# A change to a kernel

A Trainium2 kernel in raw Bass. Each change is traced through the code before it is run; then its result is given, and at the end why.

## The kernel

This version passes the check below. Parts that the changes do not touch are left out, as marked.

~~~python
from contextlib import ExitStack
import numpy as np
import concourse.bass as bass
from concourse import mybir
ALU=mybir.AluOpType; ACT=mybir.ActivationFunctionType; AX=mybir.AxisListType
F32=mybir.dt.float32; I32=mybir.dt.int32; U32=mybir.dt.uint32; BF16=mybir.dt.bfloat16
P=128; D=64; M=16384; NT=M//P; EPS=1e-5
HALVES=[(0,slice(0,D)),(1,slice(D,P))]
GI=16
AI=32
T=256; C=64; NC=T//C; LANES=2; ITERS=64//2//LANES
DECAY=-0.6065306597126334
PE_STEPS="xg h0 proj glin vtok zz ss BKt At gtk bon G1 G2 L p2 x2 p4 x4 p8 x8 EE MKV E2 Z0 Z1 W W1T Sp0 O0 U1 Sp1 O1 U2 Sp2 O2 U3 O3 yT wo".split()
# ... lines 14 to 23 stand in the diff
NE=262144; EC=NE//P
RC=EC
CW=64; NCH=RC//CW; NB=3; FPC=2
OOB=float(1<<20)
BIG=1e30
ROW=24
KBIAS=0x20000000
LOC=11; XL=7
class Lane:
    def __init__(self,banks,pe,act,dve,first):
        self.ps=banks; self.pe=pe; self.act=act; self.dve=dve; self.first=first
def merge_at(j,half):
    start=sum(14+i for i in range(1,j))
    return (start+1+(half*(1+j)))%2
def network():
    steps=[("x",1<<b,1<<lv if lv<LOC else 0) for lv in range(1,LOC+1) for b in range(lv-1,-1,-1)]
    for j in range(1,XL+1):
        steps+=[("sign",j,0),("move",2*j-1,0)]+[("x",16<<b,0) for b in range(j-1,-1,-1)]
# ... lines 42 to 48 stand in the diff
        sem=lambda n: ctx.enter_context(nc.semaphore(n))
        dram=lambda n,s,d=F32: nc.dram_tensor(n,s,d,kind="Internal").ap()
        xTd=dram("xT_d",(32*D,512)); tbl=dram("node_table",(M,ROW)); yd=dram("expert_out",(M,4*D))
        keys_d=dram("sorted_keys",(NE,)); sort_d=dram("sort_exchange",(NE,)); piv_d=dram("row_pivots",(P,RC//64)); first_d=dram("row_firsts",(P,))
        ep_d=dram("end_positions",(M+1,)); ad_e=dram("edge_dst_terms",(NE,4)); sums_d=dram("sums_sorted",(NE,ROW))
        H=sb("h_res",[P,NT,D]); ident=sb("ident",[P,P]); ones_f=sb("ones_f",[P,P])
        A0=0; C0=12164; D0=31620; TOTAL=42300; S0=TOTAL-2*RC
        arena=sb("arena",[P,TOTAL])
        def bump(off,end):
            at=[off]
            def take(shape,dt=F32):
                n=int(np.prod(shape)); n=n if dt!=BF16 else (n+1)//2
                v=arena[:,at[0]:at[0]+n]; at[0]+=n
                assert at[0]<=end,(at[0],end)
                if dt!=F32: v=v.bitcast(dt)
                if len(shape)==2: v=v.rearrange("p (a b) -> p a b",b=shape[1])
                if len(shape)==3: v=v.rearrange("p (a b c) -> p a b c",b=shape[1],c=shape[2])
                return v
            take.at=at
            return take
        PS=[pt(f"bank{k}",[P,512]) for k in range(8)]
        zero_b=sb("zero_b",[P,P],BF16); rowp_f=sb("rowp_f",[P,1]); rowp_i=sb("rowp_i",[P,1],I32); rowbase=sb("rowbase",[P,1])
        sgn_i=sb("sign_bits",[P,8],I32); sgn=sb("signs",[P,8]); sgm=sb("sign_changes",[P,8])
        thr=sb("node_thresholds",[P,NT],I32); frow=sb("row_firsts_all",[P,P]); piv=sb("pivots",[P,RC//64]); prevk=sb("previous_row_last",[P,1])
        r1=sb("search_a",[P,NT]); r2=sb("search_b",[P,NT]); r3=sb("search_c",[P,NT]); idx1=sb("pivot_row_idx",[P,NT],I32); idx2=sb("key_block_idx",[P,NT],I32)
# ... lines 74 to 82 stand in the diff
        s_sd=sem("sort_block_ready"); s_st=sem("sort_block_stored"); s_sl=sem("sort_block_loaded")
        s_ks=sem("keys_stored"); s_fr=sem("row_firsts_loaded"); s_i2=sem("search_indices_ready"); s_l2=sem("pivots_gathered"); s_l3=sem("blocks_gathered")
        s_eps=sem("end_positions_ready"); s_ep=sem("end_positions_stored"); s_epl=sem("start_positions_loaded"); s_zf=sem("zeros_for_terms_ready"); s_zs=sem("terms_zeroed")
        s_gi=sem("gather_indices_ready"); s_ads=sem("dst_terms_scattered"); s_adl=sem("dst_terms_loaded"); s_d0=sem("first_dst_gathered")
        s_gat=[sem(f"gathered_{k}") for k in range(NB)]; s_sum=sem("sums_ready"); s_sst=[sem(f"sums_stored_{k}") for k in range(NB)]
        s_xa=sem("exp_arguments_ready"); s_xd=sem("exp_done"); s_ct=sem("carry_ready"); s_cp=sem("carry_transposed"); s_ca=sem("carry_exp_arguments"); s_ce=sem("carry_exp_done")
        s_fg=sem("first_ends_gathered"); s_fw2=sem("first_ends_ready"); s_fs=sem("first_ends_scattered"); s_eg=[sem(f"ends_gathered_{g}") for g in range(NT//32)]
        s_na=sem("node_exp_arguments"); s_ne=sem("node_exp_done")
# ... lines 91 to 94 left out
        lora=front([2,P]); bg=front([D]); wo=front([2,D])
        cols=front([len(COLS)]); rows=front([5,D])
        onesblk=front([P])
        tab=front([2,2*D]); tm=front([2,D]); tst=front([4])
        embT=front([256])[0:D]; w1T=front([D])[0:D]; w2T=front([D])[0:D]; tb1=front([1])[0:D]; hT=front([256])[0:D]
# ... lines 100 to 103 left out
        s_tv=sem("table_variance")
        early=bump(front.at[0],S0); dst_i=early([EC],I32); src_i=early([EC],I32)
        L=[]
        for l in range(LANES):
            B=Lane(PS[4*l:4*l+4],sem(f"pe_step_{l}"),sem(f"act_step_{l}"),sem(f"dve_step_{l}"),1); L.append(B)
            B.ld=sem(f"tokens_loaded_{l}"); B.tk=front([512],I32)
# ... lines 110 to 119 left out
        s_w=sem("weights_loaded"); s_c=sem("masks_ready"); s_cb=sem("masks_copied"); s_prep=sem("weights_ready");
        s_t=sem("table_matmul"); s_ta=sem("table_act"); s_tt=sem("table_ready"); s_out=sem("out_stored"); s_z=sem("zeros_ready"); s_g=sem("pool_chain")
        col=lambda n: cols[:,COLS.index(n):COLS.index(n)+1]
        STEPS=dict(pe=PE_STEPS,act=ACT_STEPS,dve=DVE_STEPS)
        def mk(eng,me):
            def wait(l,i,*names):
                for e,st,sm in (("pe",PE_STEPS,L[l].pe),("act",ACT_STEPS,L[l].act),("dve",DVE_STEPS,L[l].dve)):
                    at=[st.index(nm.split(":")[1]) for nm in names if nm.split(":")[0]==e]
                    if at: eng.wait_ge(sm,i*len(st)+max(at)+(2 if e=="dve" else 1))
                if me=="pe": nc.tensor.ldweights(zero_b[:,:],tile_position=(0,0))
            return wait
        def c4(t): return t.rearrange("p (c t) -> p c t",c=4)
# ... lines 132 to 138 stand in the diff
        iot=sb("iota8",[P,8]); iot_i=sb("iota8_i",[P,8],I32); mk_i=sb("mask_iota",[P,2],I32); mkf=sb("mask_iota_f",[P,2])
        eps=sb("eps",[P,1])
        xn=bump(C0,D0)([NT,D])
        sq=bump(C0+8192,D0)([NT,D])
        lst=sb("ln_stat",[P,4,NT])
# ... lines 144 to 154 stand in the diff
            B.PT=take([4,P]); B.mx=take([8]); B.rs=take([8]); B.o=take([D]); B.oT=take([P])
        GL=lanes("gat",2,4,first=1); take=bump(C0+8192,D0)
        for B in GL:
            B.xs=take([4,D]); B.xT=take([512]); B.tm=take([4,16])
        YL=lanes("ffn1",2,4,first=1); take=bump(D0,D0+5130)
        for B in YL:
            B.xT=take([512]); B.hT=take([2,512]); B.ys=take([2,512])
        s_xst=[sem("xT_stored_0"),sem("xT_stored_1")]; s_tst=[sem("table_stored_0"),sem("table_stored_1")]
        s_xld=[sem("xT_loaded_0"),sem("xT_loaded_1")]; s_yst=[[sem(f"y{q}_stored_{l}") for l in range(2)] for q in range(2)]
        s_fw=sem("layer0_weights_loaded"); s_w2=sem("layer1_weights_loaded"); s_one=sem("ones_rows_ready")
        def need(eng,B,steps,i,*names,gate=False):
            for e,sm in (("pe",B.pe),("act",B.act),("dve",B.dve)):
                at=[steps[e].index(nm.split(":")[1]) for nm in names if nm.split(":")[0]==e]
                if at: eng.wait_ge(sm,i*len(steps[e])+max(at)+1+(B.first if e=="dve" else 0))
        def ended(eng,L,steps,iters):
            for B in L:
                for e,sm in (("pe",B.pe),("act",B.act),("dve",B.dve)):
                    eng.wait_ge(sm,iters*len(steps[e])+(B.first if e=="dve" else 0))
        def four(t): return t.rearrange("p (a b) -> p a b",a=4)
        fin=sb("final_rows",[P,3,16])
# ... lines 175 to 184 left out
        s_th=sem("gate_difference_ready"); s_tw=sem("gate_tanh_ready"); s_yl=[sem("y_loaded_0"),sem("y_loaded_1")]; s_yu=sem("y_used"); s_fn=sem("tokens_ready"); s_fv=sem("final_variance"); s_fl=sem("final_log"); s_fr2=sem("final_rstd")
        s_fin=sem("final_rows_loaded"); s_ya=sem("y_added")
# ... lines 187 to 192 left out
        def _(sp):
            sp.dma_start(dst_i, edges[1].rearrange("(p c) -> p c",p=P)).then_inc(s_ld,16)
            sp.dma_start(src_i, edges[0].rearrange("(p c) -> p c",p=P)).then_inc(s_ld,16)
            sp.dma_start(fin[:,:,:],fin_d).then_inc(s_fin,16)
# ... lines 197 to 211 left out
            with nc.allow_non_contiguous_dma(reason="one word per row"):
                sp.dma_start(first_d.unsqueeze(1),piv[:,0:1]).then_inc(s_ks,16)
            sp.dma_start(ep_d[0:1].unsqueeze(0),zrow[:,:]).then_inc(s_ep,16)
            sp.wait_ge(s_ks,48)
            sp.dma_start(frow[:,:],first_d.unsqueeze(0).broadcast_to((P,P))).then_inc(s_fr,16)
            with nc.allow_non_contiguous_dma(reason="one word per row"):
                sp.dma_start(prevk[1:P,:],keys2[0:P-1,RC-1:RC]).then_inc(s_fr,16)
# ... lines 219 to 227 stand in the diff
            with nc.allow_non_contiguous_dma(reason="node order"):
                sp.dma_start(ep_d[1:M+1].rearrange("(t q) -> q t",q=P),endp[:,:]).then_inc(s_ep,16)
                sp.wait_ge(s_ep,32)
                sp.dma_start(startp[:,:],ep_d[0:M].rearrange("(t q) -> q t",q=P)).then_inc(s_epl,16)
# ... lines 232 to 234 left out
            sp.dma_start(ad_e.rearrange("(p a b) f -> p a (b f)",p=P,a=16),zfill.unsqueeze(1).broadcast_to((P,16,512))).then_inc(s_zs,16)
            with sp.Fori(0,GI) as i:
                for l in range(2):
                    need(sp,GL[l],G_STEPS,i,"act:xTs")
                    sp.dma_start(x4[:,bass.ds(i*2+l,1),:],GL[l].xT[0:D].unsqueeze(1)).then_inc(s_xst[l],16)
                    need(sp,GL[l],G_STEPS,i,"dve:rd")
                    sp.dma_start(t4[:,bass.ds((i*2+l)*4,4),:],nodeG[:,bass.ds((i*2+l)*4,4),:]).then_inc(s_tst[l],16)
            ended(sp,GL,G_STEPS,GI)
            for l in range(2): sp.wait_ge(s_xst[l],16*GI); sp.wait_ge(s_tst[l],16*GI)
            def y_load(i):
                for l in range(2):
                    if i: need(sp,YL[l],Y_STEPS,i-1,"pe:h3")
                    sp.dma_start(YL[l].xT[0:D].unsqueeze(1),x4[:,i*2+l:i*2+l+1,:]).then_inc(s_xld[l],16)
            def y_store(i):
                for q in range(2):
                    for l in range(2):
                        need(sp,YL[l],Y_STEPS,i,f"dve:b{q}")
                        sp.dma_start(y4[:,(i*2+l)*4:(i*2+l)*4+4,q,:],four(YL[l].ys[:,q,:])).then_inc(s_yst[q][l],16)
            y_load(0)
            sp.wait_ge(s_ads,16*NT)
# ... lines 255 to 261 left out
            for q in range(2):
                for l in range(2): sp.wait_ge(s_yst[q][l],16*GI)
            yv=yd.rearrange("(n p) f -> p n f",p=P)
            def y_in(i,first):
                for b in range(2):
                    if not first: sp.wait_ge(s_yu,2*i+b-1)
                    sp.dma_start(yb[b],yv[:,bass.ds((i*2+b)*8,8),:]).then_inc(s_yl[b],16)
# ... lines 269 to 272 left out
            sp.dma_start(out.rearrange("(n p) f -> p n f",p=P), H[:,:,:]).then_inc(s_out,16)
            sp.wait_ge(s_out,16)
        @block.gpsimd
        def _(pool):
            G=nc.gpsimd; n=[0]
            def lk(ins):
                n[0]+=1; ins.then_inc(s_g,1); pool.wait_ge(s_g,n[0])
# ... lines 280 to 287 left out
            G.memset(ones_f[:,:],1.0).then_inc(s_mc,1)
            pool.wait_ge(s_mc,1)
            lk(G.memset(raw[:,:,:],0.0))
            lk(G.memset(graw[:,:,:],0.0)); lk(G.memset(wo[:,:,:],0.0)); G.memset(lora[:,:,:],0.0).then_inc(s_z,1)
# ... lines 292 to 307 left out
            G.memset(zfill,0.0).then_inc(s_zf,1)
            pool.wait_ge(s_i2,1)
            for t in range(NT):
                G.indirect_dma_start(out=land2[:,t,:],out_offset=None,in_=piv_d,in_offset=bass.IndirectOffsetOnAxis(ap=idx1[:,t:t+1],axis=0)).then_inc(s_l2,16)
            pool.wait_ge(s_i2,2)
            for t in range(NT):
                G.indirect_dma_start(out=land3[:,t,:],out_offset=None,in_=keysb,in_offset=bass.IndirectOffsetOnAxis(ap=idx2[:,t:t+1],axis=0)).then_inc(s_l3,16)
            pool.wait_ge(s_gi,1); pool.wait_ge(s_zs,16)
            for i in range(GI):
                for l in range(2):
                    need(pool,GL[l],G_STEPS,i,"dve:rd")
                    for t in range((i*2+l)*4,(i*2+l)*4+4):
                        G.indirect_dma_start(out=ad_e,out_offset=bass.IndirectOffsetOnAxis(ap=sidx[:,t:t+1],axis=0),
                            in_=nodeG[:,t,20:24],in_offset=None,bounds_check=NE-1,oob_is_err=False).then_inc(s_ads,16)
            ended(pool,GL,G_STEPS,GI)
            for l in range(2): pool.wait_ge(s_tst[l],16*GI)
            G.indirect_dma_start(out=dst0,out_offset=None,in_=tbl,in_offset=bass.IndirectOffsetOnAxis(ap=didx[:,0:1],axis=0)).then_inc(s_d0,16)
# ... lines 325 to 337 left out
        def _(pe):
            mm=lambda o,a,b,st=True,sp_=True: nc.tensor.matmul(o,a,b,start=st,stop=sp_,skip_group_check=True)
# ... lines 340 to 349 left out
            def it(i):
                def step(fn):
                    for l in range(LANES):
                        B=L[l]
                        r=fn(l,B,lambda *n: wait(l,i,*n))
                        r.then_inc(B.pe,1)
                def xg(l,B,w):
# ... lines 357 to 362 left out
                def h0(l,B,w):
# ... lines 364 to 368 left out
                def proj(l,B,w):
# ... lines 370 to 396 left out
                def each(o,a,b,l,B):
# ... lines 398 to 522 left out
                def wof(l,B,w):
                    w("act:yTs")
                    for t in range(2):
                        r=mm(B.ps[0][:,T+t*P:T+(t+1)*P],B.yT[:,t*P:(t+1)*P],wo[:,:,:].rearrange("p h d -> p (h d)"))
                    return r
                step(wof)
            idh=i64
# ... lines 530 to 567 stand in the diff
                    for B in AL:
                        need(pe,B,A_STEPS,i,*names)
                        fn(B).then_inc(B.pe,1)
                def xT(B):
                    pe.wait_ge(B.dve,i*len(A_STEPS["dve"])+1)
                    return mm(B.ps[0][0:D,0:P],B.xs,ident[:,:])
                step(xT,"act:xs")
                def qkv(B):
# ... lines 576 to 596 left out
            with pe.Fori(0,GI) as i:
                def step(fn,*names):
                    for B in GL:
                        need(pe,B,G_STEPS,i,*names)
                        fn(B).then_inc(B.pe,1)
                def xT(B):
                    for t in range(4): r=mm(B.ps[0][0:D,t*P:(t+1)*P],B.xs[:,t,:],ident[:,:])
                    return r
# ... lines 605 to 611 left out
                def h(e,B): return mm(B.ps[e%2][:,:],lw1[0:D,e,:],B.xT[0:D])
                def y(e,B):
                    for t in range(4): r=mm(four(B.ps[2+e//2][:,:])[:,t,(e%2)*D:(e%2+1)*D],B.hT[:,e%2,t*P:(t+1)*P],lw2[:,e,:])
                    return r
# ... lines 616 to 629 left out
            nc.tensor.transpose(PS[1][:,32:52],cM[0:20,0:P],ident[0:20,0:20]).then_inc(s_cp,1)
        @block.scalar
        def _(act):
            A=nc.scalar
            act.wait_ge(s_t,1)
            A.activation(hT[:,:],L[0].ps[0][0:D,0:256],ACT.Relu,bias=tb1[:,0:1]).then_inc(s_ta,1)
            for k in range(2):
# ... lines 637 to 639 left out
                A.activation(tst[:,0:2],tst[:,0:2],ACT.Exp,scale=-0.5).then_inc(s_ta,1)
# ... lines 641 to 643 left out
            for l in range(LANES): act.dma_start(L[l].tk[:,:],xr[l:l+1,:].broadcast_to((P,512))).then_inc(L[l].ld,16)
            def it(i):
                def step(fn,*need):
                    for l in range(LANES):
                        wait(l,i,*need)
                        fn(L[l]).then_inc(L[l].act,1)
                step(lambda B:A.copy(B.h0[:,:,:],B.ps[1][:,0:T].rearrange("p (c t) -> p c t",c=4)),"pe:h0")
                for l in range(LANES):
                    wait(l,i,"dve:oneh")
                    act.dma_start(L[l].tk[:,:],xr[bass.ds((i+1)*LANES+l,1),:].broadcast_to((P,512))).then_inc(L[l].ld,16)
# ... lines 654 to 690 left out
            def norm_act(k):
                for c in range(2):
                    h=slice(c*D,(c+1)*D)
                    nl[0]+=1; act.wait_ge(s_la,nl[0])
                    A.activation(sq[:,h,:],xn[:,h,:],ACT.Square).then_inc(s_lb,1)
                    nl[0]+=1; act.wait_ge(s_la,nl[0])
                    A.activation(lst[:,2,h],lst[:,1,h],ACT.Ln,scale=1.0/D,bias=eps[:,0:1]).then_inc(s_lc,1)
# ... lines 698 to 715 stand in the diff
                def step(fn,*names):
                    for l,B in enumerate(AL):
                        need(act,B,A_STEPS,i,*names)
                        fn(B,l).then_inc(B.act,1)
                def xs(B,l):
                    return A.copy(B.xs.unsqueeze(1),xn[:,bass.ds(i*4+l,1),:])
                step(xs)
# ... lines 723 to 731 left out
            def gat(i,first):
                def step(fn,*names):
                    for l,B in enumerate(GL):
                        need(act,B,G_STEPS,i,*names)
                        fn(B,l).then_inc(B.act,1)
                step(lambda B,l:A.copy(B.xs,xn[:,bass.ds((i*2+l)*4,4),:]))
                def xTs(B,l):
# ... lines 739 to 748 left out
            for j in range(NCH):
                for i in range(FPC*j,min(FPC*j+FPC,GI)):
                    for u in range(4):
                        for B in YL:
                            need(act,B,Y_STEPS,i,f"pe:h{u}")
                            A.activation(B.hT[:,u%2,:],B.ps[u%2][:,:],ACT.Gelu,bias=lb1[:,u:u+1]).then_inc(B.act,1)
# ... lines 755 to 760 left out
            for g in range(NG):
# ... lines 762 to 765 left out
                A.activation(F.st[:,2,:],F.st[:,1,:],ACT.Ln,scale=1.0/16,bias=eps[:,0:1]).then_inc(s_fl,1)
                act.wait_ge(s_fl,g+1)
                A.activation(F.st[:,3,:],F.st[:,2,:],ACT.Exp,scale=-0.5).then_inc(s_fr2,1)
                act.wait_ge(s_th,g+1)
                A.activation(F.dd,F.dd,ACT.Tanh,scale=0.5).then_inc(s_tw,1)
        @block.vector
        def _(dve):
            V=nc.vector; n=[0]
            def lk(ins):
                n[0]+=1; ins.then_inc(s_v,1); dve.wait_ge(s_v,n[0])
# ... lines 776 to 816 left out
            h0=tab[:,:,D:2*D]; xl=tab[:,:,0:D]
            lk(V.tensor_tensor(h0,L[0].ps[1][:,0:2*D].rearrange("p (v d) -> p v d",v=2),bc(0),ALU.add))
            def norm(dst,k):
                lk(V.tensor_reduce(tst[:,2:4],h0,AX.X,ALU.add))
                lk(V.tensor_scalar(tst[:,2:4],tst[:,2:4],1.0/D,None,ALU.mult))
                lk(V.tensor_tensor(dst,h0,tst[:,2:4].unsqueeze(2).broadcast_to((P,2,D)),ALU.subtract))
                lk(V.tensor_tensor(tm[:,:,:],dst,dst,ALU.mult))
                lk(V.tensor_reduce(tst[:,2:4],tm[:,:,:],AX.X,ALU.add))
                V.tensor_scalar(tst[:,2:4],tst[:,2:4],1.0/D,EPS,ALU.mult,ALU.add).then_inc(s_tv,1)
                dve.wait_ge(s_ta,3+2*k)
                lk(V.tensor_tensor(dst,dst,tst[:,0:2].unsqueeze(2).broadcast_to((P,2,D)),ALU.mult))
# ... lines 828 to 839 left out
            def exchange(d,up):
# ... lines 841 to 845 left out
                else:
                    x,y=(t.rearrange("p (g u b w d) -> p g u b w d",u=2,b=up//(2*d),w=2,d=d) for t in (x,y))
                    for u in range(2):
                        V.tensor_tensor(y[:,:,u,:,0,:],x[:,:,u,:,0,:],x[:,:,u,:,1,:],ALU.max if u else ALU.min)
                        last=V.tensor_tensor(y[:,:,u,:,1,:],x[:,:,u,:,0,:],x[:,:,u,:,1,:],ALU.min if u else ALU.max)
# ... lines 851 to 888 left out
            def it(i):
                def step(fn,*need):
                    for l in range(LANES):
                        wait(l,i,*need)
                        fn(L[l],l).then_inc(L[l].dve,1)
# ... lines 894 to 940 left out
                step(lambda B,l:V.tensor_tensor(H[:,bass.ds((i*LANES+l)*4,4),:].rearrange("p (h t) d -> p h t d",t=2),B.ps[0][:,T:2*T].rearrange("p (t h d) -> p h t d",t=2,h=2),B.h0[:,:,:].rearrange("p (h t) d -> p h t d",t=2),ALU.add),"pe:wo","act:h0s")
            for i in range(ITERS): it(i)
            while at[0]<SORT: sort_step()
            for l in range(LANES):
                dve.wait_ge(L[l].ld,16*(ITERS+1))
                dve.wait_ge(L[l].pe,ITERS*len(PE_STEPS)); dve.wait_ge(L[l].act,ITERS*len(ACT_STEPS)); dve.wait_ge(L[l].dve,ITERS*len(DVE_STEPS)+1)
            lk(V.memset(eps[:,:],EPS))
# ... lines 948 to 954 stand in the diff
                    V.scalar_tensor_tensor(out=dst[:,h,:],in0=row(0),scalar=-1.0/D,in1=src[:,h,:],op0=ALU.mult,op1=ALU.add).then_inc(s_la,1)
# ... lines 956 to 1012 stand in the diff
            lk(V.tensor_scalar(mk_i[:,0:1],mk_i[:,0:1],6,None,ALU.logical_shift_right))
            lk(V.tensor_copy(mkf[:,:],mk_i[:,:]))
            V.tensor_scalar(hmask,iot[:,:],mkf[:,1:2],None,ALU.is_equal)
            V.tensor_scalar(vmask,iot[:,0:2],mkf[:,0:1],None,ALU.is_equal)
            for B in AL:
                V.memset(B.xT[D:D+1],1.0); V.memset(B.oT[D:D+1],1.0)
# ... lines 1019 to 1023 left out
            def prepare(i):
                ki=K[0].bitcast(I32); kd=K[1].bitcast(I32)
                if i==13:
                    dve.wait_ge(s_l2,16*NT)
# ... lines 1028 to 1032 left out
                if i==24:
                    dve.wait_ge(s_l3,16*NT)
# ... lines 1035 to 1068 left out
            for i in range(AI):
                prepare(i)
                def step(fn,*names):
                    for l,B in enumerate(AL):
                        need(dve,B,A_STEPS,i,*names)
                        fn(B,l).then_inc(B.dve,1)
# ... lines 1075 to 1084 left out
                def hh(B,l):
                    v=H[:,bass.ds(i*4+l,1),:]
                    return V.tensor_tensor(v,v,B.ps[0][:,448:512].unsqueeze(1),ALU.add)
# ... lines 1088 to 1091 left out
            with dve.Fori(0,GI) as i:
                def step(fn,*names):
                    for l,B in enumerate(GL):
                        need(dve,B,G_STEPS,i,*names)
                        if not names[1:]: dve.wait_ge(B.dve,i*len(G_STEPS["dve"])+1)
                        fn(B,l).then_inc(B.dve,1)
# ... lines 1098 to 1106 left out
            def bias1(i):
                for q in range(2):
                    for l,B in enumerate(YL):
# ... lines 1110 to 1112 left out
                        V.tensor_tensor(v(B.ys[:,q,:]),v(B.ps[2+q][:,:]),b4(lb2[:,2*q:2*q+2,:].rearrange("p a b -> p (a b)")),ALU.add).then_inc(B.dve,1)
            head=lambda f: f//4 if f<16 else f-16
            for j in range(NCH):
# ... lines 1116 to 1120 left out
                for f in range(4):
                    last=V.tensor_tensor_scan(adx[:,cs,f],cont[:,cs],adx[:,cs,f],0.0 if j==0 else adx[:,c0-1,f:f+1],ALU.mult,ALU.add)
# ... lines 1123 to 1127 left out
                for f in range(4):
                    last=V.tensor_tensor_scan(mm_[:,1:CW+1,f],neg[:,cs],ee[:,:,f],carry[:,1-b,20+f:21+f],ALU.add,ALU.max)
# ... lines 1130 to 1132 left out
                V.tensor_tensor(xe[:,0],xe[:,0],mm_[:,1:CW+1,:],ALU.subtract).then_inc(s_xa,1)
# ... lines 1134 to 1138 left out
                for f in range(20):
                    last=V.tensor_tensor_scan(R[:,:,f],xe[:,0,:,head(f)],R[:,:,f],carry[:,1-b,f:f+1],ALU.mult,ALU.add)
# ... lines 1141 to 1147 left out
            V.tensor_copy(rowx[:,2,:],rowk[:,6:7].broadcast_to((P,20))).then_inc(s_ct,1)
# ... lines 1149 to 1155 left out
            V.tensor_tensor(cT[0:20,3,:],cT[0:20,3,:],cM[0:20,1:P+1],ALU.subtract).then_inc(s_ca,1)
            dve.wait_ge(s_ce,1)
            lk(V.tensor_tensor(cT[0:20,4,:],cT[0:20,4,:],cT[0:20,0,:],ALU.mult))
            V.tensor_tensor_scan(cS[0:20,1:P+1],cT[0:20,3,:],cT[0:20,4,:],0.0,ALU.mult,ALU.add).then_inc(s_ct,1)
# ... lines 1160 to 1165 left out
            V.tensor_tensor(fixw[:,1,:],crow[:,1,16:20],fixw[:,1,:],ALU.subtract).then_inc(s_ca,1)
            dve.wait_ge(s_ce,2)
            f4=lambda t: t.rearrange("p (g e) -> p g e",e=4); w4=lambda k: fixw[:,k,:].unsqueeze(2).broadcast_to((P,4,4))
            for k,t in ((0,fixr),(1,crow[:,0,:])):
                V.tensor_tensor(f4(t[:,0:16]),f4(t[:,0:16]),w4(k),ALU.mult)
                last=V.tensor_tensor(t[:,16:20],t[:,16:20],fixw[:,k,:],ALU.mult)
            lk(last)
            V.tensor_tensor(fixr[:,0:20],fixr[:,0:20],crow[:,0,:],ALU.add).then_inc(s_fw2,1)
            dve.wait_ge(s_fin,16)
            for g in range(NG):
# ... lines 1176 to 1185 left out
                V.tensor_tensor(F.nx[:,1],esf[:,ts,:],F.den,ALU.subtract).then_inc(s_na,1)
# ... lines 1187 to 1199 left out
                V.tensor_reduce(F.st[:,1,:],F.asq,AX.X,ALU.add).then_inc(s_fv,1)
# ... lines 1201 to 1211 left out
                V.tensor_tensor(F.dd,F.m8[:,:,0],F.m8[:,:,1],ALU.subtract).then_inc(s_th,1)
# ... lines 1213 to 1221 left out
                for u in range(GT//8):
                    k=g*(GT//8)+u; b=k%2
                    dve.wait_ge(s_yl[b],16*(k//2)+16)
                    V.tensor_tensor(ey(yt),ey(yb[b]),F.wf4[:,u*8:u*8+8,:].unsqueeze(3).broadcast_to((P,8,4,D)),ALU.mult).then_inc(s_yu,1)
                    dve.wait_ge(s_yu,k+1)
                    lk(V.tensor_tensor(yt[:,:,0:2*D],yt[:,:,0:2*D],yt[:,:,2*D:4*D],ALU.add))
                    lk(V.tensor_tensor(yt[:,:,0:D],yt[:,:,0:D],yt[:,:,D:2*D],ALU.add))
# ... lines 1229 to 1235 stand in the diff
    from concourse import mybir as _mybir
    from concourse.bass_utils import run_bass_kernel_spmd as _run
    a={k:_np.asarray(v) for k,v in q.items()}
    two=lambda w: _np.concatenate([w,w],0)
    c=lambda w: w.reshape(-1,1)
    rep=lambda v: _np.broadcast_to(v,(128,)+v.shape)
    aug=lambda w,b: _np.concatenate([w,b[None]],0)
    part=lambda p: {n[len(p):]:v for n,v in a.items() if n.startswith(p)}
    tok,g,f,t,m=part('L0_tok_'),part('L0_attn_'),part('L0_ffn_'),part('L1_attn_'),part('L1_ffn_')
    ins=dict(x=_np.concatenate([a['x'],_np.zeros((4,256),a['x'].dtype)]),embT=tok['emb_table'].T,w1T=tok['W1'][:,:64].T,tb1=c(tok['b1']),w2T=tok['W2'].T,
        rows=rep(_np.stack([tok['b2'],tok['gamma'],tok['beta'],g['gn_w'],g['gn_b']])),
# ... lines 1247 to 1253 stand in the diff
    nc = _bacc.Bacc("TRN2", target_bir_lowering=False, num_devices=1)
    arrays, args = {}, []
    for name in _NAMES:
        v = _np.ascontiguousarray(ins[name])
        arrays[f"in_{name}_dram"] = v
        args.append(nc.dram_tensor(f"in_{name}_dram", v.shape, _mybir.dt.from_np(v.dtype), kind="ExternalInput").ap())
    args.append(nc.dram_tensor("out_dram", (16384, 64), _mybir.dt.float32, kind="ExternalOutput").ap())
# ... lines 1261 to 1263 left out
~~~

## The check

Each version is built for the chip and then run in the instruction-level simulator with its race detector on. The run must end, and the outputs must be finite and agree with the reference within bounds. A version can fail by a data race, a semaphore race, a deadlock, NaN or inf, wrong values, a read of memory that it has not written, or a refusal by the build. The simulator fills memory that was never written with NaN and refuses most reads of bytes that still belong to an earlier tile. The race detector takes semaphore waits and drains, with what follows from them, as order. Queue order serves between TensorE's matmuls and transposes, except in the row-tile case below; on another engine it does not order a compute instruction's write after an earlier compute instruction's read, whatever the distance. It also counts as data races, when nothing orders them, two engines on one PSUM bank and 32-partition quadrant, reads included; two matmuls from different row tiles of one tiling mode into one bank and quadrant; and two Pool instructions in which different Q7 cores both read or both write the same 16 partitions, the cores being counted from each operand's start partition. A wait on an engine's compute instruction covers its earlier compute instructions. Most reads of SBUF or PSUM bytes last written under another tensor's name are refused, padding included.

## Change 1, to the kernel above

~~~diff
--- before.py
+++ after.py
@@ -14,10 +14,6 @@
 ACT_STEPS="h0s xs V th za sgt tw ta sq e1 e2 e3 lnk rn BKs Ats gts bons p2s p4s p8s EEs MKVs E2s Z0s W1Ts S1 S2 S3 Os osq lnv rstd yTs".split()
 DVE_STEPS="oneh sg w cs cm a kq ssm kn A R b0 B t1 kp K rk g1 g2 l o d1 d2 d4 d8 Z1 W U1 U2 U3 mu oc var on gw gb bv ob og h".split()
 COLS="b_w b_a k_k k_a r_k mr mw mk mv ma mg b_w2 b_a2 nk_a".split()
-F_STEPS=dict(
-    pe=["xT","lg","h0","h1"]+[s for e in range(8) for s in ([f"y{e}",f"h{e+2}"] if e<6 else [f"y{e}"])]+["wT","bias"],
-    act=["xTs","lgs","th"]+[f"g{e}" for e in range(8)]+["wTs"],
-    dve="xg xb mx mi mf dd w1 w2 q0 q1 q0w q1w wf".split()+[f"{s}{p}" for p in range(4) for s in ("ym","ya","yb")]+["ab","h"])
 A_STEPS=dict(pe="xT qkv sc PT pv oT pj".split(), act="xs xTs q ex PTs oTs".split(), dve="kb vb mx sb sm rc on h".split())
 G_STEPS=dict(pe="xT hg".split(), act="xs xTs hgs".split(), dve="ms rs md rd".split())
 Y_STEPS=dict(pe=["h0","h1","y0","h2","y1","h3","y2","y3"], act=[f"g{e}" for e in range(4)], dve=["b0","b1"])
@@ -42,7 +38,7 @@
         steps+=[("move",2*j,0)]+[("x",1<<b,0) for b in range(LOC-1,-1,-1)]
     return steps
 def prog(nc, x, embT_d, w1T_d, tb1_d, w2T_d, rows_d, proj_d, wv_d, ag_d, lora_d, bg_d, wo_d, cols_d,
-         gam_d, wr_d, w1_d, b1_d, w2_d, b2_d, qkv_d, proj1_d, wg_d, att_d, lw1_d, lb1_d, lw2_d, lb2_d, fin_d, edges, out):
+         gam_d, wr_d, br_d, w1_d, b1_d, w2_d, b2_d, qkv_d, proj1_d, wg_d, att_d, lw1_d, lb1_d, lw2_d, lb2_d, fin_d, edges, out):
     with ExitStack() as ctx:
         sb=lambda n,s,d=F32: ctx.enter_context(nc.sbuf_tensor(n,s,d))
         pt=lambda n,s,d=F32: ctx.enter_context(nc.psum_tensor(n,s,d))
@@ -74,9 +70,9 @@
         endp=sb("end_pos",[P,NT]); startp=sb("start_pos",[P,NT]); none_=sb("no_edges",[P,NT]); sidx=sb("start_idx",[P,NT],I32); eidx=sb("end_idx",[P,NT],I32)
         zrow=sb("zero_word",[1,1]); rowk=sb("row_flags",[P,8]); rowi=sb("row_ints",[P,8],I32); fidx=sb("first_end_idx",[P,1],I32); didx=sb("first_dst_idx",[P,1],I32)
         sorting=bump(S0,TOTAL); K=[sorting([RC]),sorting([RC])]
-        late=bump(A0,C0); gidx=late([RC],I32); cont=late([RC]); neg=late([RC]); nodeG=late([NT,ROW]); zfill=late([512]); esf=late([NT,4])
-        rowx=late([3,20]); crow=late([2,20]); fixr=late([ROW]); fixw=late([2,4]); dst0=late([ROW]); cT=late([5,P]); cM=late([P+1]); cS=late([P+1])
-        land2=bump(A0,C0)([NT,32]); land3=bump(A0,C0)([NT,64]); same=bump(3*RC,C0)([RC])
+        late=bump(A0,C0); gidx=late([RC],I32); cont=late([RC]); neg=late([RC]); nodeG=late([NT,ROW]); esf=late([NT,4])
+        rowx=late([3,20]); crow=late([2,20]); fixr=late([ROW]); fixw=late([2,4]); dst0=late([ROW]); cT=late([5,P]); cM=late([P+1]); cS=late([P+1]); zfill=bump(11400,C0)([512])
+        land2=bump(D0,TOTAL)([NT,32]); land3=bump(A0,C0)([NT,64]); same=bump(3*RC,C0)([RC])
         strm=bump(C0,D0); adx=strm([RC,4]); rch=strm([NB*CW,ROW]).rearrange("p (s c) f -> p s c f",s=NB)
         ee=strm([CW,4]); mm_=strm([CW+1,4]); xe=strm([2*CW,4]).rearrange("p (k c) f -> p k c f",k=2); carry=strm([2,ROW])
         s_ld=sem("edges_loaded"); s_const=sem("constants_ready"); s_v=sem("dve_step"); s_key=sem("keys_ready")
@@ -132,7 +128,7 @@
         halves=HALVES
         s_mc=sem("layer_masks_ready")
         con=bump(D0+4400,S0)
-        fgam=con([2,D]); fwr=con([8]); fw1=con([8,P]); fb1=con([8]); fw2=con([8,D]); fb2=con([D])
+        fgam=con([2]); fwr=con([8]); fbr=con([8]); fw1=con([8,P]); fb1=con([8]); fw2=con([8,D]); fb2=con([D]); i2=con([D])
         con2=bump(D0+5130,S0)
         aw=con2([3*D]); ap=con2([D]); hmask=con2([8]); vmask=con2([2])
         gw=con2([16]); gatt=con2([2,16]); lw1=con2([4,P]); lb1=con2([4]); lw2=con2([4,D]); lb2=con2([4,D])
@@ -144,11 +140,19 @@
         s_la=sem("norm_to_act"); s_lb=sem("norm_from_act"); s_lc=sem("norm_log")
         def lanes(pref,n,banks,first=0):
             return [Lane(PS[l*banks:(l+1)*banks],sem(f"{pref}_pe_{l}"),sem(f"{pref}_act_{l}"),sem(f"{pref}_dve_{l}"),first) for l in range(n)]
-        FL=lanes("ffn0",2,4); take=bump(C0+8192,D0)
-        for B in FL:
-            B.xs=take([4,D]); B.xT=take([512]); B.hT=take([2,512]); B.lg=take([4,8]); B.mx=take([4,8])
-            B.mi=take([4,8],U32); B.mf=take([4,2]); B.dm=take([1]); B.dd=take([4]); B.w12=take([4,2])
-            B.q=take([2,32]); B.wf=take([4,8]); B.tmp=take([4,2,D]); B.acc=take([4,D]); B.wTs=take([512])
+        big=bump(A0,C0); xTa=big([NT//2,P]); sel=big([8,P])
+        take=bump(C0+8192,D0)
+        GC=NT//2; lgs=take([GC,8]); t8=take([GC,8]); q0=take([GC,8]); q1=take([GC,8]); lg2=take([GC,8])
+        m1=take([GC]); m2=take([GC]); i1=take([GC]); dd0=take([GC]); w12=take([2,GC]); iom=take([8]); pm_i=take([1],I32); pm=take([1])
+        wfa=take([NT+4,8]); gT=take([8,512])
+        FL=[]
+        for l in range(2):
+            B=Lane(PS[4*l:4*l+4],None,None,None,0); FL.append(B)
+            B.hT=big([2,512]); B.hS=take([2,512]); B.oT=take([512])
+            B.h,B.g,B.y,B.bk=(sem(f"ffn0_{n}_{l}") for n in ("hidden","gates_spread","summed","turned_back"))
+            B.ge,B.ev,B.mu,B.ha=(sem(f"ffn0_{n}_{l}") for n in ("gelu","sum_copied","gated","added"))
+        s_xn=sem("ffn0_norm_half"); s_xt=sem("ffn0_turned"); s_xs=sem("ffn0_turned_copied"); s_lg=sem("ffn0_logits"); s_gd=sem("ffn0_gate_difference"); s_gt=sem("ffn0_gate_tanh")
+        s_gw=sem("ffn0_gates"); s_wt=sem("ffn0_gates_turned"); s_ws=sem("ffn0_gates_copied"); s_fc=sem("ffn0_constants"); NK=NT//8
         AL=lanes("attn1",4,2,first=1); take=bump(C0+8192,D0)
         for B in AL:
             B.xs=take([D]); B.xT=take([P]); B.Q=take([P]); B.K=take([8,D]); B.V=take([2,D]); B.E=take([8,D])
@@ -219,9 +223,9 @@
             for l in range(LANES):
                 sp.wait_ge(L[l].ld,16*(ITERS+1))
                 sp.wait_ge(L[l].dve,ITERS*len(DVE_STEPS)+1); sp.wait_ge(L[l].pe,ITERS*len(PE_STEPS)); sp.wait_ge(L[l].act,ITERS*len(ACT_STEPS))
-            for dst,src in [(fgam[:,:,:],gam_d),(fwr[0:D+1],wr_d),(fw1[0:D],w1_d),(fb1[:,:],b1_d),(fw2[:,:,:],w2_d),(fb2[0:8],b2_d)]:
+            for dst,src in [(fgam,gam_d),(fwr,wr_d),(fbr,br_d),(fw1,w1_d),(fb1,b1_d),(fw2,w2_d)]+[(fb2[32*k:32*k+8],b2_d) for k in range(4)]:
                 sp.dma_start(dst,src).then_inc(s_fw,16)
-            ended(sp,FL,F_STEPS,GI)
+            for B in FL: sp.wait_ge(B.ha,NK); sp.wait_ge(B.y,8*NK)
             for dst,src in [(aw[0:D+1],qkv_d),(ap[0:D+1],proj1_d),(gw[0:D],wg_d),(gatt,att_d),(lw1[0:D],lw1_d),(lb1,lb1_d),(lw2,lw2_d),(lb2,lb2_d)]:
                 sp.dma_start(dst,src).then_inc(s_w2,16)
             sp.wait_ge(s_eps,1)
@@ -530,38 +534,63 @@
             with pe.Fori(0,ITERS) as i:
                 it(i)
             for l in range(LANES): pe.wait_ge(L[l].dve,ITERS*len(DVE_STEPS)+1)
-            pe.wait_ge(s_mc,1); pe.wait_ge(s_fw,16*6)
-            pe.wait_ge(s_one,1)
-            with pe.Fori(0,GI) as i:
-                def step(fn,*names):
-                    for B in FL:
-                        need(pe,B,F_STEPS,i,*names)
-                        fn(B).then_inc(B.pe,1)
-                def xT(B):
-                    for t in range(4): r=mm(B.ps[3][0:D,t*P:(t+1)*P],B.xs[:,t,:],ident[:,:])
-                    return r
-                step(xT,"dve:xb")
-                def lg(B):
-                    for t in range(4): r=mm(B.ps[3][:,t*8:(t+1)*8],B.xT[0:D+1,t*P:(t+1)*P],fwr[0:D+1])
-                    return r
-                step(lg,"act:xTs")
-                h=lambda e: (lambda B: mm(B.ps[e%2][:,:],fw1[0:D,e,:],B.xT[0:D]))
-                step(h(0)); step(h(1))
-                for e in range(8):
-                    def y(B):
-                        for t in range(4): r=mm(four(B.ps[2][:,:])[:,t,(e%2)*D:(e%2+1)*D],B.hT[:,e%2,t*P:(t+1)*P],fw2[:,e,:])
-                        return r
-                    step(y,f"act:g{e}",*([f"dve:ym{e//2-1}"] if e>=2 and e%2==0 else []))
-                    if e<6: step(h(e+2))
-                def wT(B):
-                    for t in range(4): r=mm(B.ps[3][0:8,t*P:(t+1)*P],B.wf[:,t,:],ident[:,:])
-                    return r
-                step(wT,"dve:wf")
-                def bias(B):
-                    for t in range(4): r=mm(B.ps[3][:,t*D:(t+1)*D],B.wTs[0:8,t*P:(t+1)*P],fb2[0:8])
-                    return r
-                step(bias,"act:wTs")
-            ended(pe,FL,F_STEPS,GI)
+            pe.wait_ge(s_mc,1); pe.wait_ge(s_fw,16*10); pe.wait_ge(s_fc,1)
+            def turned(g):
+                pe.wait_ge(s_xn,g//8+1)
+                if g>=2: pe.wait_ge(s_xs,g-1)
+                for u in range(4): r=nc.tensor.transpose(PS[g%2][:,u*P:(u+1)*P],xn[:,8*g+2*u:8*g+2*u+2,:].rearrange("p a d -> p (a d)"),ident[:,:])
+                r.then_inc(s_xt,1)
+            def logits(g):
+                pe.wait_ge(s_xs,g+1)
+                for u in range(4):
+                    for l,s in HALVES: r=mm(PS[(2,6)[g//8]+l][:,(4*(g%8)+u)*8:(4*(g%8)+u+1)*8],xTa[s,4*g+u,:],fwr[s,:])
+                r.then_inc(s_lg,1)
+            turned(0)
+            for g in range(1,NK+1):
+                if g<NK: turned(g)
+                logits(g-1)
+            for b in range(8):
+                pe.wait_ge(s_gw,b//4+1)
+                if b>=4: pe.wait_ge(s_ws,b-3)
+                for k in range(4):
+                    for u in range(4):
+                        t=8*(2*b+k//2)+2*u+k%2
+                        r=mm(PS[(4,5,0,1)[b%4]][32*k:32*k+32,u*P:(u+1)*P],wfa[:,t:t+4,:].rearrange("p a b -> p (a b)"),ident[:,:])
+                r.then_inc(s_wt,1)
+            pe.wait_ge(s_ws,8); pe.wait_ge(s_xs,NK)
+            LAST=8*NK
+            def hidden(l,n):
+                B=FL[l]; s=HALVES[l][1]
+                if n>=2: pe.wait_ge(B.ge,n-1)
+                mm(B.ps[n%2][:,:],fw1[s,n%8,:],xTa[s,4*(n//8):4*(n//8)+4,:].rearrange("p u t -> p (u t)")).then_inc(B.h,1)
+            def spread(l,n):
+                B=FL[l]; k=n//8; s=32*((k%2)*2+l)
+                if n: pe.wait_ge(B.mu,n)
+                mm(B.ps[2][:,:],sel[s:s+8,n%8,:],gT[s:s+8,k//2,:]).then_inc(B.g,1)
+            def summed(l,n):
+                B=FL[l]; e=n%8; k=n//8; s=32*((k%2)*2+l); o=HALVES[e%2][1]
+                pe.wait_ge(B.mu,n+1)
+                if e==0:
+                    if k: pe.wait_ge(B.ha,k)
+                    mm(B.ps[3][0:D,:],fb2[s:s+8,:],gT[s:s+8,k//2,:],True,False)
+                mm(B.ps[3][o,:],fw2[:,e,:],B.hS[:,n%2,:],e==1,e>=6).then_inc(B.y,1)
+            def back(l,k):
+                B=FL[l]
+                pe.wait_ge(B.ev,k+1)
+                for u in range(4): r=mm(B.ps[3][:,u*D:(u+1)*D],B.oT[:,u*P:(u+1)*P],i2)
+                r.then_inc(B.bk,1)
+            for n in range(2):
+                for l in range(2): hidden(l,n)
+            for l in range(2): spread(l,0)
+            for n in range(LAST):
+                for l in range(2):
+                    if n%8==0 and n: back(l,n//8-1)
+                    summed(l,n)
+                    if n+1<LAST: spread(l,n+1)
+                for l in range(2):
+                    if n+2<LAST: hidden(l,n+2)
+            for l in range(2): back(l,NK-1)
+            for B in FL: pe.wait_ge(B.ha,NK); pe.wait_ge(B.ge,LAST); pe.wait_ge(B.mu,LAST)
             pe.wait_ge(s_w2,16*8)
             with pe.Fori(0,AI) as i:
                 def step(fn,*names):
@@ -698,18 +727,28 @@
                     act.wait_ge(s_lc,nl[0]//2)
                     A.activation(lst[:,3,h],lst[:,2,h],ACT.Exp,scale=-0.5).then_inc(s_lb,1)
             norm_act(0); norm_act(1)
-            with act.Fori(0,GI) as i:
-                def step(fn,*names):
+            act.wait_ge(s_fw,16*10)
+            for g in range(NK):
+                act.wait_ge(s_xt,g+1)
+                A.activation(xTa[:,4*g:4*g+4,:].rearrange("p u t -> p (u t)"),PS[g%2][:,:],ACT.Identity,scale=fgam[:,0:1],bias=fgam[:,1:2]).then_inc(s_xs,1)
+            for c in range(2):
+                act.wait_ge(s_gd,c+1)
+                A.activation(dd0,dd0,ACT.Tanh,scale=0.5).then_inc(s_gt,1)
+                for b in range(4*c,4*c+4):
+                    act.wait_ge(s_wt,b+1)
+                    A.copy(gT[:,b,:],PS[(4,5,0,1)[b%4]][:,:]).then_inc(s_ws,1)
+            for n in range(8*NK):
+                for B in FL:
+                    act.wait_ge(B.h,n+1)
+                    if n>=2: act.wait_ge(B.mu,n-1)
+                    A.activation(B.hT[:,n%2,:],B.ps[n%2][:,:],ACT.Gelu,bias=fb1[:,n%8:n%8+1]).then_inc(B.ge,1)
+                if n%8==0 and n or n==8*NK-1:
+                    k=n//8-1 if n<8*NK-1 else NK-1
                     for B in FL:
-                        need(act,B,F_STEPS,i,*names)
-                        fn(B).then_inc(B.act,1)
-                step(lambda B:A.copy(B.xT[0:D],B.ps[3][0:D,:]),"pe:xT")
-                step(lambda B:A.copy(B.lg.rearrange("p a b -> p (a b)"),B.ps[3][:,0:32]),"pe:lg")
-                step(lambda B:A.activation(B.dd,B.dd,ACT.Tanh,scale=0.5),"dve:dd")
-                for e in range(8):
-                    step(lambda B:A.activation(B.hT[:,e%2,:],B.ps[e%2][:,:],ACT.Gelu,bias=fb1[:,e:e+1]),f"pe:h{e}")
-                step(lambda B:A.copy(B.wTs[0:8],B.ps[3][0:8,:]),"pe:wT")
-            ended(act,FL,F_STEPS,GI)
+                        act.wait_ge(B.y,8*k+8)
+                        if k: act.wait_ge(B.bk,k)
+                        A.copy(B.oT,B.ps[3][:,:]).then_inc(B.ev,1)
+            for B in FL: act.wait_ge(B.ha,NK)
             norm_act(2)
             s_=slice
             with act.Fori(0,AI) as i:
@@ -948,7 +987,7 @@
             dve.wait_ge(s_mc,1)
             lk(V.tensor_copy(iot[:,:],iot_i[:,:]))
             nl=[0]; nb=[0]
-            def norm(src,dst):
+            def norm(src,dst,each=None):
                 for c in range(2):
                     h=slice(c*D,(c+1)*D); row=lambda k: lst[:,k,h].unsqueeze(2).broadcast_to((P,D,D))
                     lk(V.tensor_reduce(lst[:,0,h],src[:,h,:],AX.X,ALU.add))
@@ -956,57 +995,53 @@
                     nl[0]+=1; nb[0]+=1; dve.wait_ge(s_la,nl[0]); dve.wait_ge(s_lb,nb[0])
                     V.tensor_reduce(lst[:,1,h],sq[:,h,:],AX.X,ALU.add).then_inc(s_la,1)
                     nl[0]+=1; nb[0]+=1; dve.wait_ge(s_lb,nb[0])
-                    lk(V.tensor_tensor(dst[:,h,:],dst[:,h,:],row(3),ALU.mult))
+                    last=V.tensor_tensor(dst[:,h,:],dst[:,h,:],row(3),ALU.mult)
+                    if each is None: lk(last)
+                    else: last.then_inc(each,1); dve.wait_ge(each,c+1)
             norm(H[:,:,:],xn)
-            norm(xn,xn)
-            for B in FL:
-                V.memset(B.mf[:,:,:],0.0)
-                last=V.memset(B.xT[D:D+1],1.0)
-            last.then_inc(s_one,1)
-            dve.wait_ge(s_one,1)
-            dve.wait_ge(s_fw,16*6)
             b4=lambda t: t.unsqueeze(1).broadcast_to((P,4)+tuple(t.shape[1:]))
-            with dve.Fori(0,GI) as i:
-                def step(fn,*names):
-                    for l,B in enumerate(FL):
-                        need(dve,B,F_STEPS,i,*names)
-                        fn(B,l).then_inc(B.dve,1)
-                step(lambda B,l:V.tensor_tensor(B.xs,xn[:,bass.ds((i*2+l)*4,4),:],b4(fgam[:,0,:]),ALU.mult))
-                step(lambda B,l:V.tensor_tensor(B.xs,B.xs,b4(fgam[:,1,:]),ALU.add),"dve:xg")
-                def mx(B,l):
-                    V.tensor_copy(B.dm[:,0:1],B.mf[:,0,0:1])
-                    for t in range(4): r=V.max(B.mx[:,t,:],B.lg[:,t,:])
-                    return r
-                step(mx,"act:lgs")
-                def mi(B,l):
-                    V.tensor_copy(B.dm[:,0:1],B.mx[:,0,0:1])
-                    for t in range(4): r=V.max_index(B.mi[:,t,:],B.mx[:,t,:],B.lg[:,t,:])
-                    return r
-                step(mi,"dve:mx")
-                step(lambda B,l:V.tensor_copy(B.mf,B.mi[:,:,0:2]),"dve:mi")
-                step(lambda B,l:V.tensor_tensor(B.dd,B.mx[:,:,0],B.mx[:,:,1],ALU.subtract))
-                step(lambda B,l:V.tensor_scalar(B.w12[:,:,0],B.dd,0.5,0.5,ALU.mult,ALU.add),"act:th")
-                step(lambda B,l:V.tensor_scalar(B.w12[:,:,1],B.dd,-0.5,0.5,ALU.mult,ALU.add))
-                i8=iot[:,:].unsqueeze(1).broadcast_to((P,4,8)); q8=lambda B,k: B.q[:,k,:].rearrange("p (a b) -> p a b",a=4)
-                e8=lambda t: t.unsqueeze(2).broadcast_to((P,4,8))
-                for k in range(2):
-                    step(lambda B,l:V.tensor_tensor(q8(B,k),i8,e8(B.mf[:,:,k]),ALU.is_equal),"dve:mf")
-                for k in range(2):
-                    step(lambda B,l:V.tensor_tensor(q8(B,k),q8(B,k),e8(B.w12[:,:,k]),ALU.mult),"dve:q1","dve:w2")
-                step(lambda B,l:V.tensor_tensor(B.wf,q8(B,0),q8(B,1),ALU.add),"dve:q1w")
-                for p in range(4):
-                    step(lambda B,l:V.tensor_tensor(B.tmp,B.ps[2][:,:].rearrange("p (t e d) -> p t e d",t=4,e=2),B.wf[:,:,2*p:2*p+2].unsqueeze(3).broadcast_to((P,4,2,D)),ALU.mult),f"pe:y{2*p+1}",*(["dve:wf"] if p==0 else [f"dve:yb{p-1}"]))
-                    if p==0:
-                        step(lambda B,l:V.tensor_copy(B.acc,B.tmp[:,:,0,:]),f"dve:ym{p}")
-                    else:
-                        step(lambda B,l:V.tensor_tensor(B.acc,B.acc,B.tmp[:,:,0,:],ALU.add),f"dve:ym{p}")
-                    step(lambda B,l:V.tensor_tensor(B.acc,B.acc,B.tmp[:,:,1,:],ALU.add),f"dve:ya{p}")
-                step(lambda B,l:V.tensor_tensor(B.acc,B.acc,four(B.ps[3][:,0:256]),ALU.add),"pe:bias","dve:yb3")
-                def hh(B,l):
-                    v=H[:,bass.ds((i*2+l)*4,4),:]
-                    return V.tensor_tensor(v,v,B.acc,ALU.add)
-                step(hh,"dve:ab")
-            ended(dve,FL,F_STEPS,GI)
+            norm(xn,xn,s_xn)
+            V.tensor_scalar(iom,iot[:,:],-8.0,None,ALU.add)
+            V.memset(wfa[:,NT:NT+4,:],0.0)
+            V.tensor_copy(i2[0:D],ident[0:D,0:D]); V.tensor_copy(i2[D:P],ident[D:P,D:P])
+            lk(V.tensor_scalar(pm_i,rowp_i[:,:],31,None,ALU.bitwise_and))
+            lk(V.tensor_copy(pm,pm_i))
+            lk(V.tensor_scalar(t8[:,0,:],iot[:,:],pm[:,0:1],None,ALU.is_equal))
+            V.tensor_copy(sel,t8[:,0,:].unsqueeze(2).broadcast_to((P,8,P))).then_inc(s_fc,1)
+            dve.wait_ge(s_fc,1)
+            dve.wait_ge(s_fw,16*10)
+            g8=lambda t: t.unsqueeze(2).broadcast_to((P,GC,8)); r8=lambda t: t.unsqueeze(1).broadcast_to((P,GC,8))
+            for c in range(2):
+                dve.wait_ge(s_lg,8*c+8)
+                for l in range(2): last=V.tensor_tensor(lgs.rearrange("p (v l) e -> p v l e",l=2)[:,:,l,:],PS[(2,6)[c]+l][:,0:256].rearrange("p (t e) -> p t e",e=8),fbr.unsqueeze(1).broadcast_to((P,GC//2,8)),ALU.add)
+                lk(last)
+                for lv,m,q in ((lgs,m1,q0),(lg2,m2,q1)):
+                    lk(V.tensor_reduce(m,lv,AX.X,ALU.max))
+                    lk(V.tensor_tensor(t8,lv,g8(m),ALU.is_equal))
+                    lk(V.tensor_tensor(t8,t8,r8(iom),ALU.mult))
+                    lk(V.tensor_reduce(i1,t8,AX.X,ALU.min))
+                    lk(V.tensor_tensor(q,r8(iom),g8(i1),ALU.is_equal))
+                    if q is q0: lk(V.scalar_tensor_tensor(out=lg2,in0=q,scalar=-BIG,in1=lgs,op0=ALU.mult,op1=ALU.add))
+                V.tensor_tensor(dd0,m1,m2,ALU.subtract).then_inc(s_gd,1)
+                dve.wait_ge(s_gt,c+1)
+                V.tensor_scalar(w12[:,0,:],dd0,0.5,0.5,ALU.mult,ALU.add)
+                lk(V.tensor_scalar(w12[:,1,:],dd0,-0.5,0.5,ALU.mult,ALU.add))
+                V.tensor_tensor(q0,q0,g8(w12[:,0,:]),ALU.mult)
+                lk(V.tensor_tensor(q1,q1,g8(w12[:,1,:]),ALU.mult))
+                V.tensor_tensor(wfa[:,c*GC:(c+1)*GC,:],q0,q1,ALU.add).then_inc(s_gw,1)
+                dve.wait_ge(s_gw,c+1)
+            for x in range(8*NK+1):
+                for l,B in enumerate(FL):
+                    if x%8==1 and x>1 or x==8*NK:
+                        k=x//8-1
+                        dve.wait_ge(B.bk,k+1)
+                        v=H[:,8*k:8*k+8,:].rearrange("p (u a) d -> p u a d",a=2)[:,:,l,:]
+                        V.tensor_tensor(v,v,B.ps[3][:,0:256].rearrange("p (u d) -> p u d",u=4),ALU.add).then_inc(B.ha,1)
+                    if x<8*NK:
+                        dve.wait_ge(B.ge,x+1); dve.wait_ge(B.g,x+1)
+                        if x>=2: dve.wait_ge(B.y,x-1)
+                        V.tensor_tensor(B.hS[:,x%2,:],B.hT[:,x%2,:],B.ps[2][:,:],ALU.mult).then_inc(B.mu,1)
+            for B in FL: dve.wait_ge(B.ha,NK); dve.wait_ge(B.y,8*NK); dve.wait_ge(B.bk,NK); dve.wait_ge(B.ge,8*NK); dve.wait_ge(B.ev,NK)
             norm(H[:,:,:],xn)
             V.memset(eps[:,:],EPS)
             lk(V.tensor_scalar(mk_i[:,1:2],mk_i[:,0:1],63,3,ALU.bitwise_and,ALU.logical_shift_right))
@@ -1229,7 +1264,7 @@
                     v=H[:,k*8:k*8+8,:]
                     lk(V.tensor_tensor(v,v,yt[:,:,0:D],ALU.add))
             V.tensor_copy(rowbase[:,:],rowp_f[:,:]).then_inc(s_fn,1)
-_NAMES="x embT w1T tb1 w2T rows proj wv ag lora bg wo cols gam wr w1 b1 w2 b2 qkv proj1 wg att lw1 lb1 lw2 lb2 fin edges".split()
+_NAMES="x embT w1T tb1 w2T rows proj wv ag lora bg wo cols gam wr br w1 b1 w2 b2 qkv proj1 wg att lw1 lb1 lw2 lb2 fin edges".split()
 def kernel(**q):
     import numpy as _np
     import concourse.bacc as _bacc
@@ -1247,7 +1282,7 @@
         proj=_np.stack([g['W_r'],g['W_k'],g['A_w'],g['A_a']],1),wv=two(g['W_v']),ag=g['A_g'],
         lora=_np.stack([g['B_w'],g['B_a']],1),bg=g['B_g'],wo=g['W_o'],
         cols=_np.concatenate([two(c(g[n])) for n in ('b_w','b_a','k_k','k_a','r_k')]+[two(c(g['x_mix'][j])) for j in (0,1,2,3,4,5)],1),
-        gam=rep(_np.stack([f['gamma'],f['beta']])),wr=aug(f['Wr'],f['br']),w1=f['W1'].transpose(1,0,2),b1=f['b1'].T,w2=f['W2'].transpose(1,0,2),b2=f['b2'],
+        gam=two(_np.stack([f['gamma'],f['beta']],1)),wr=two(f['Wr']),br=rep(f['br']),w1=two(f['W1'].transpose(1,0,2)),b1=f['b1'].T,w2=f['W2'].transpose(1,0,2),b2=f['b2'],
         qkv=aug(t['qkv_w'],t['qkv_b']),proj1=aug(t['proj_w'],t['proj_b']),wg=m['W_gat'],att=rep(_np.stack([m['att_src'].reshape(16),m['att_dst'].reshape(16)])),
         lw1=m['W1'].transpose(1,0,2),lb1=m['b1'].T,lw2=m['W2'].transpose(1,0,2),lb2=rep(m['b2']),
         fin=rep(_np.stack([m['b_gat'],m['ln_gamma'],m['ln_beta']])),edges=m['edge_index'])
~~~

### Trace

1. The diff in order.
- F_STEPS goes. `br_d` joins the arguments.
- `zfill` moves to 11400 and `land2` to D0.
- con: `fgam`, `fwr`, `fbr`, `fw1`, `fb1`, `fw2`, `fb2`, `i2`.
- FL lanes are rebuilt on `big` (`xTa`, `sel`, `hT`) and `take` (gates, `wfa`, `gT`, `hS`, `oT`) with new semaphores.
- SP: ten `s_fw` DMAs and a new end wait.
- PE: transposes (banks 0,1), logits (2,3,6,7), gate turns (4,5,0,1), then `hidden`, `spread`, `summed`, `back`.
- ACT: scaled copies, tanh, `gT`, Gelu, `oT`.
- DVE: `norm(...,each)`, top-2, gating, H add.
- Host: `gam`, `wr`, `br`, `w1`.

2. Space in words.
- con: 2+8+8+1024+8+512+64+64 = 1690. From D0+4400 = 36020 it ends at 37710; S0 = 42300-4096 = 38204.
- big: 8192+1024+2·1024 = 11264, below zfill's 11400..11912 and C0 = 12164.
- take: 2560+256+128+8+2+1056+4096 = 8106, plus 2·(1024+512) = 11178, against D0-(C0+8192) = 11264.
- late without zfill ends at 10782. land2 is 31620..35716, below con.
- All fit. The arena is one tensor, so its views share a name.

3. Loads. SP issues six DMAs plus four of `fb2[32*k:32*k+8]`, ten in all, and PE, ACT and DVE wait for 16*10. Shapes: gam (128,2), wr (128,8), br (128,8), w1 (128,8,128), w2 (128,8,64), b2 (8,64). Each matches its view.

4. Turning. Group g transposes tiles 8g+2u and 8g+2u+1, so partition a*64+d holds tile 8g+2u+a. `pe.wait_ge(s_xn,g//8+1)` gives half 0 for g=0..7 and half 1 for g=8..15. Bank g%2 is reused after `s_xs` reaches g-1, the copy of g-2. ACT finishes `norm_act(1)` first, and that depends on DVE only. DVE waits for nothing from PE before `s_fc`, so this start-up closes no cycle.

5. Could the logits put two row tiles in one bank? Rows 0..63 write bank 2 (or 6), and rows 64..127 bank 3 (or 7). Columns run (4(g%8)+u)*8, at most 256, and `(v l)` restores tile 2(4g+u)+l. DVE reads banks 2,3 at `s_lg` 8 while PE goes on in 6,7. No conflict.

6. Does `take` overwrite `sq` too early? norm's reduce of `sq` increments `s_la`; ACT then produces the rstd and increments `s_lb`, which DVE awaits. The `each` wait follows. Writing `iom`, `wfa` and `lgs` is ordered behind that read.

7. Top-2. `iom` is index-8, so the min of mask·iom is the first maximal index. `lg2` subtracts BIG there. tanh(0.5·d) gives w=0.5±0.5·tanh, the two-way softmax. Unlocked operations (`w12[:,0,:]`, `q0`) precede an `lk` on DVE, and a wait covers earlier instructions. At c=1, `dd0` is rewritten after its reads were waited on.

8. Gate turn. b=0: k=0 takes tiles 0,2,4,6; k=3 takes 9,11,13,15. Later use has s=32·((k'%2)·2+l) and block k'//2, matching t=8k'+2u+l. At b=3, k=3, u=3, t=63, so `wfa[:,63:67]` reads tiles 64..66 of the second half with only `s_gw`≥1 in hand. Is that a race with DVE's c=1 write? DVE writes after `dve.wait_ge(s_gt,2)`. ACT issues that tanh after its c=0 copies, which waited `s_wt`≥4, so after the PE read. Is the content unwritten? Those words lie at take offset 3466 onward, inside `sq`, filled with finite squares in the same arena. They reach only rows 32k+8 and up; `gT[s:s+8]` never uses them. At b=7 t reaches 127, and tiles 128..131 are memset. Closed.

9. `sel`: `rowp_i & 31` equal to e gives ones at p%32=e, so `spread` broadcasts gate e over 128 rows. The fill of `rowp_i` is left out; its name and `rowp_f` fit the partition number. Row tile s changes with k, but `pe.wait_ge(B.mu,n)` orders each new write of bank 2 or 6 after the earlier read.

10. Accumulation in `ps[3]`. At e=0 the bias matmul starts on partitions 0..63, then fw2 adds with start False. At e=1 start is True on 64..127. The Trainium skill's PSUM page confines a start's clearing to the bank and the quadrants written, so the even sum survives. The bias uses a 32-row tile and fw2 all 128 rows, which are not row tiles of one mode. `i2` stacks two identities, so `back` adds even and odd sums. `back` clears its bank's bits, harmless with disjoint overwritten columns; the next bias waits `ha`≥k.

11. Is there a cycle at n=8? ACT's Gelu 8 needs h 9, issued at the end of n=6. ACT then waits y 8 (issued at n=7) and gives ev 1. PE `back` gives bk 1. DVE x=8 needs g 9 (issued at n=7), giving mu 9; x=9 takes bk 1, gives ha 1, then waits g 10. PE's `summed(0,8)` needs mu 9 and ha 1, both available, then issues spread 9. Lane 1 needs DVE's lane-0 x=9, whose inputs are issued by then. Progress.

12. Middle and last trips. n=64: `back` k=7, ev 8, ha 8 at x=65. n=127: h 128, ge 128, mu 128, y 128; ACT copies k=15, `back(l,15)` follows, and DVE x=128 gives ha 16. Buffers: hT waits mu n-1, hS waits y x-1, banks 0/1 wait ge n-1, oT waits bk k. Each releases the user two trips back, or one for oT.

13. Removed `s_one` increment: does anything still expect it? The printed PE attention code waits `s_w2` and `B.dve`, with first=1, and not `s_one`. Lines 1019 to 1023 are left out; nothing printed needs it.

14. End of phase. SP overlays con2 on fw1, fw2 and i2 after ha 16 and y 128; ha implies bk, hence the i2 reads. y implies mu and ge, covering fb1. PE waits ha, ge and mu before attention reuses banks. DVE adds waits on y, bk, ge and ev. land2 ends at 35716, clear of con2; the YL buffers on D0 are loaded only after the GL loop.

15. Weighing. No fault follows from the printed lines. The riskiest new access is `wfa[:,t:t+4,:]` at t=63, closed by ACT's `act.wait_ge(s_wt,b+1)` before the second tanh and DVE's `dve.wait_ge(s_gt,c+1)`. Residual risk lies in left-out lines around `s_one`, `rowp_i`, and the gates of `zfill` and `land2`. The forecast is a pass.

Verdict before the run: it passes the check (chance of passing: 80 in 100).

### Result

The version passed the check.

## Why change 1 passed

A near version failed with a data race:

~~~text
RaceCondition: Single-core race (core 0)
WRITE(arena) without proper synchronization with prior op WRITE(arena) which is Pool instruction #31, but this WRITE is only synchronized with Pool instructions through #30.
Prior Instruction I-599 :  PL Memset wait:S[act_step_1]>=544 out=[dt.float32@arena_set+9216:[[42300, 128], [1, 512]]] mode=Const constant=0  update:S[zeros_for_terms_ready]++1
Current Instruction I-11957 : ACT Activation wait:S[ffn0_hidden_0]>=1 out=[dt.float32@arena_set+9216:[[42300, 128], [1, 512]]] in=[dt.float32@bank0_set:[[512, 128], [1, 512]], dt.float32@arena_set+37062:[[42300, 128], [1, 1]], 1, 0] func=ActivationFunctionType.Gelu  update:S[ffn0_gelu_0]++1
~~~

From that version to this one:

~~~diff
--- before.py
+++ after.py
@@ -71,6 +71,6 @@
         zrow=sb("zero_word",[1,1]); rowk=sb("row_flags",[P,8]); rowi=sb("row_ints",[P,8],I32); fidx=sb("first_end_idx",[P,1],I32); didx=sb("first_dst_idx",[P,1],I32)
         sorting=bump(S0,TOTAL); K=[sorting([RC]),sorting([RC])]
-        late=bump(A0,C0); gidx=late([RC],I32); cont=late([RC]); neg=late([RC]); nodeG=late([NT,ROW]); zfill=late([512]); esf=late([NT,4])
-        rowx=late([3,20]); crow=late([2,20]); fixr=late([ROW]); fixw=late([2,4]); dst0=late([ROW]); cT=late([5,P]); cM=late([P+1]); cS=late([P+1])
+        late=bump(A0,C0); gidx=late([RC],I32); cont=late([RC]); neg=late([RC]); nodeG=late([NT,ROW]); esf=late([NT,4])
+        rowx=late([3,20]); crow=late([2,20]); fixr=late([ROW]); fixw=late([2,4]); dst0=late([ROW]); cT=late([5,P]); cM=late([P+1]); cS=late([P+1]); zfill=bump(11400,C0)([512])
         land2=bump(D0,TOTAL)([NT,32]); land3=bump(A0,C0)([NT,64]); same=bump(3*RC,C0)([RC])
         strm=bump(C0,D0); adx=strm([RC,4]); rch=strm([NB*CW,ROW]).rearrange("p (s c) f -> p s c f",s=NB)
@@ -1001,4 +1001,5 @@
             norm(H[:,:,:],xn)
             b4=lambda t: t.unsqueeze(1).broadcast_to((P,4)+tuple(t.shape[1:]))
+            norm(xn,xn,s_xn)
             V.tensor_scalar(iom,iot[:,:],-8.0,None,ALU.add)
             V.memset(wfa[:,NT:NT+4,:],0.0)
@@ -1009,5 +1010,4 @@
             V.tensor_copy(sel,t8[:,0,:].unsqueeze(2).broadcast_to((P,8,P))).then_inc(s_fc,1)
             dve.wait_ge(s_fc,1)
-            norm(xn,xn,s_xn)
             dve.wait_ge(s_fw,16*10)
             g8=lambda t: t.unsqueeze(2).broadcast_to((P,GC,8)); r8=lambda t: t.unsqueeze(1).broadcast_to((P,GC,8))
~~~

The easiest place to break was reused arena space. The new `big=bump(A0,C0)` lays `xTa` on 0..8192, `sel` on 8192..9216, and the two `hT` buffers up to 11264. Pool's `G.memset(zfill,0.0)` runs early: the near run's message shows it with the wait act_step_1>=544, that is 16·34, the end of the token phase (the Pool lines just before it are left out).

In the near version `zfill` followed `nodeG` in `late`, at 3·2048+3072 = 9216, exactly lane 0's `hT[:,0]`. The message names that pair: Pool Memset I-599 and Gelu I-11957, both writing 512 words at arena_set+9216. ACT was synchronized with Pool only through #30, and the memset is #31. The deciding rule, two writes with nothing ordering them, comes from the message and the stated check.

Here `zfill=bump(11400,C0)([512])` occupies 11400..11912, clear of `big`, of `late` (ends 10782) and of `land3` (ends 8192).

The other differing line matters too. `sq` and the gate scratch both start at C0+8192. The near version wrote `iom` and the spare `wfa` rows before `norm(xn,xn,s_xn)`, whose Squares overwrite them (its run stopped at the race). Here the norm comes first, and its final waits put those writes behind the last use of `sq`.

On a chip. No chip run of this version is shown, and a pass in the simulator leaves that open.

The trace in hindsight. The forecast was right. Step 2 decided the near version's point: `big` ends at 11264, below 11400, and `late` ends at 10782. It checked the space but never tied it to the early, unordered Pool memset, and step 15 left the "gates of `zfill`" as residual risk. Step 6 covered the second differing line by placing the `iom` and `wfa` writes after the reads of `sq`. Recounts agree: con 1690, take 11178 of 11264, t=63 for b=3, k=3, u=3, and the wait values at n=8, 64 and 127. Steps 9 and 13 rested on left-out lines (the fill of `rowp_i`, any remaining use of `s_one`); the simulator pass settles both for the check.

To carry over. When a change lays new buffers over an arena region thought idle, list every early write by another engine into it, such as a memset gated only by a previous phase, and compare word ranges; also check that constants placed over a scratch buffer are written after its last use.
